# Per-slot completion semaphores for the streamed weight loads, and an ordered load of the broadcast B rows, in a fused Mamba and FFN block

A Trainium2 kernel in raw Bass, reviewed for correctness before it was run.

## The reference

~~~python
import numpy as np
import jax
import jax.numpy as jnp
def _softmax(x, axis=-1):
    return jax.nn.softmax(x, axis=axis)
def _gelu(x):
    return jax.nn.gelu(x, approximate=True)
def _silu(x):
    return jax.nn.silu(x)
def _sigmoid(x):
    return jax.nn.sigmoid(x)
def _layernorm(x, axis=-1, eps=1e-05):
    m = jnp.mean(x, axis=axis, keepdims=True)
    v = jnp.var(x, axis=axis, keepdims=True)
    return (x - m) / jnp.sqrt(v + eps)
def _scatter_add(tgt, idx, src, axis=0):
    return tgt.at[idx].add(src)
def _segment_sum(src, seg, n):
    return jax.ops.segment_sum(src, seg, n)
kernel_name = 'mk_prb_d1_jaxref_r8_7f5ccd'
def setup_inputs(seed: int=0):
    np.random.seed(seed)
    _w = jnp.asarray
    def _L0_attn_setup():
        import jax, jax.numpy as jnp
        import numpy as np
        H = 512
        D = 1024
        N = 16
        K = 4
        R = 32
        BATCH = 1
        L = 256
        EPS = 1e-06
        def _rmsnorm(x, w):
            return x * jax.lax.rsqrt(jnp.mean(x * x, axis=-1, keepdims=True) + EPS) * w
        key = jax.random.key(seed)
        ks = jax.random.split(key, 10)
        s = 0.02
        return {'hidden_states': jax.random.normal(ks[0], (BATCH, L, H), jnp.float32), 'W_in': jax.random.normal(ks[1], (2 * D, H), jnp.float32) * s, 'conv_w': jax.random.normal(ks[2], (D, K), jnp.float32) * s, 'conv_b': jax.random.normal(ks[3], (D,), jnp.float32) * s, 'Wx': jax.random.normal(ks[4], (R + 2 * N, D), jnp.float32) * s, 'dt_ln_w': jnp.ones((R,), jnp.float32), 'b_ln_w': jnp.ones((N,), jnp.float32), 'c_ln_w': jnp.ones((N,), jnp.float32), 'Wdt': jax.random.normal(ks[5], (D, R), jnp.float32) * s, 'dt_bias': jax.random.normal(ks[6], (D,), jnp.float32) * s, 'A': -jnp.exp(jax.random.normal(ks[7], (D, N), jnp.float32) * 0.5), 'D_param': jnp.ones((D,), jnp.float32), 'W_out': jax.random.normal(ks[8], (H, D), jnp.float32) * s}
    _L0_attn_in = _L0_attn_setup()
    def _L0_ffn_setup():
        import jax, jax.numpy as jnp
        import numpy as np
        HD, M = (512, 1792)
        key = jax.random.key(seed)
        k_x, k_g, k_u, k_d = jax.random.split(key, 4)
        scale = 1.0 / np.sqrt(HD)
        x = jax.random.normal(k_x, (4, 256, HD), dtype=jnp.float16)
        W_gate = jax.random.normal(k_g, (M, HD), dtype=jnp.float16) * jnp.float16(scale)
        W_up = jax.random.normal(k_u, (M, HD), dtype=jnp.float16) * jnp.float16(scale)
        W_down = jax.random.normal(k_d, (HD, M), dtype=jnp.float16) * jnp.float16(1.0 / np.sqrt(M))
        return {'x': x, 'W_gate': W_gate, 'W_up': W_up, 'W_down': W_down}
    _L0_ffn_in = _L0_ffn_setup()
    _d = {'L0_attn_hidden_states': _L0_attn_in['hidden_states'], 'L0_attn_W_in': _L0_attn_in['W_in'], 'L0_attn_conv_w': _L0_attn_in['conv_w'], 'L0_attn_conv_b': _L0_attn_in['conv_b'], 'L0_attn_Wx': _L0_attn_in['Wx'], 'L0_attn_dt_ln_w': _L0_attn_in['dt_ln_w'], 'L0_attn_b_ln_w': _L0_attn_in['b_ln_w'], 'L0_attn_c_ln_w': _L0_attn_in['c_ln_w'], 'L0_attn_Wdt': _L0_attn_in['Wdt'], 'L0_attn_dt_bias': _L0_attn_in['dt_bias'], 'L0_attn_A': _L0_attn_in['A'], 'L0_attn_D_param': _L0_attn_in['D_param'], 'L0_attn_W_out': _L0_attn_in['W_out'], 'L0_ffn_W_gate': _L0_ffn_in['W_gate'], 'L0_ffn_W_up': _L0_ffn_in['W_up'], 'L0_ffn_W_down': _L0_ffn_in['W_down']}
    _x0 = _d['L0_attn_hidden_states']
    _d['L0_attn_hidden_states'] = jax.random.normal(jax.random.fold_in(jax.random.key(seed), 1), (2, 1024, 512), dtype=_x0.dtype)
    del _x0
    return _d
def reference(L0_attn_hidden_states, L0_attn_W_in, L0_attn_conv_w, L0_attn_conv_b, L0_attn_Wx, L0_attn_dt_ln_w, L0_attn_b_ln_w, L0_attn_c_ln_w, L0_attn_Wdt, L0_attn_dt_bias, L0_attn_A, L0_attn_D_param, L0_attn_W_out, L0_ffn_W_gate, L0_ffn_W_up, L0_ffn_W_down):
    def _L0_attn_ref(hidden_states, W_in, conv_w, conv_b, Wx, dt_ln_w, b_ln_w, c_ln_w, Wdt, dt_bias, A, D_param, W_out):
        import jax, jax.numpy as jnp
        import numpy as np
        H = 512
        D = 1024
        N = 16
        K = 4
        R = 32
        BATCH = 1
        L = 256
        EPS = 1e-06
        def _rmsnorm(x, w):
            return x * jax.lax.rsqrt(jnp.mean(x * x, axis=-1, keepdims=True) + EPS) * w
        proj = hidden_states @ W_in.T
        u, gate = jnp.split(proj, 2, axis=-1)
        x = jnp.transpose(u, (0, 2, 1))
        x = jax.lax.conv_general_dilated(x, conv_w[:, None, :], window_strides=(1,), padding=[(K - 1, 0)], dimension_numbers=('NCH', 'OIH', 'NCH'), feature_group_count=D)
        u = jax.nn.silu(jnp.transpose(x, (0, 2, 1)) + conv_b)
        ssm_p = u @ Wx.T
        dt, Bm, Cm = jnp.split(ssm_p, [R, R + N], axis=-1)
        dt = _rmsnorm(dt, dt_ln_w)
        Bm = _rmsnorm(Bm, b_ln_w)
        Cm = _rmsnorm(Cm, c_ln_w)
        delta = jax.nn.softplus(dt @ Wdt.T + dt_bias)
        def step(state, xs):
            d_t, B_t, C_t, u_t = xs
            dA = jnp.exp(d_t[..., None] * A)
            state = dA * state + (d_t * u_t)[..., None] * B_t[:, None, :]
            y_t = jnp.einsum('bdn,bn->bd', state, C_t)
            return (state, y_t)
        init = jnp.zeros((hidden_states.shape[0], D, N), hidden_states.dtype)
        xs = (jnp.swapaxes(delta, 0, 1), jnp.swapaxes(Bm, 0, 1), jnp.swapaxes(Cm, 0, 1), jnp.swapaxes(u, 0, 1))
        _, ys = jax.lax.scan(step, init, xs)
        y = jnp.swapaxes(ys, 0, 1) + u * D_param
        y = y * jax.nn.silu(gate)
        return y @ W_out.T
    def _L0_ffn_ref(x, W_gate, W_up, W_down):
        import jax, jax.numpy as jnp
        import numpy as np
        HD, M = (512, 1792)
        gate = jnp.einsum('bsh,mh->bsm', x, W_gate)
        up = jnp.einsum('bsh,mh->bsm', x, W_up)
        h = jax.nn.silu(gate) * up
        out = jnp.einsum('bsm,hm->bsh', h, W_down)
        return out
    x = L0_attn_hidden_states
    xn = _layernorm(x, axis=-1)
    x = x + _L0_attn_ref(xn, L0_attn_W_in, L0_attn_conv_w, L0_attn_conv_b, L0_attn_Wx, L0_attn_dt_ln_w, L0_attn_b_ln_w, L0_attn_c_ln_w, L0_attn_Wdt, L0_attn_dt_bias, L0_attn_A, L0_attn_D_param, L0_attn_W_out) + _L0_ffn_ref(xn, L0_ffn_W_gate, L0_ffn_W_up, L0_ffn_W_down)
    return x
_drawn_inputs = setup_inputs
def setup_inputs(seed=0):
    import zlib
    import numpy as np
    out = dict(_drawn_inputs(seed))
    spreads = {'L0_attn_dt_ln_w': (1.0, 0.6),
     'L0_attn_b_ln_w': (1.0, 0.6),
     'L0_attn_c_ln_w': (1.0, 0.6),
     'L0_attn_D_param': (1.0, 0.6)}
    factors = {'L0_attn_W_in': 6.037,
     'L0_attn_conv_w': 6.165,
     'L0_attn_conv_b': 5.093,
     'L0_attn_Wx': 5.766,
     'L0_attn_Wdt': 8.0,
     'L0_attn_dt_bias': 8.0,
     'L0_attn_A': 8.0,
     'L0_attn_W_out': 5.241,
     'L0_ffn_W_gate': 3.441,
     'L0_ffn_W_up': 3.234,
     'L0_ffn_W_down': 3.234}
    for name, (base, spread) in spreads.items():
        noise = np.random.default_rng([zlib.crc32(name.encode()), seed]).standard_normal(out[name].shape)
        drawn = base * np.exp(spread * noise) if base else spread * noise
        out[name] = jnp.asarray(drawn.astype(out[name].dtype))
    for name, factor in factors.items():
        out[name] = (out[name] * factor).astype(out[name].dtype)
    return out
~~~

## The kernel before

This version failed with a semaphore race:

~~~text
SemaphoreRace: PE (I-2232) waits for semaphore $103 win_in >= 16, which can be met by SP (I-82) (incremented it to 16) and also by SP (I-83) (incremented it to 32): on hardware the wait may pass after either.
~~~

~~~python
from contextlib import ExitStack
import concourse.bass as bass
from concourse import mybir
F32 = mybir.dt.float32
F32R = mybir.dt.float32r
F16 = mybir.dt.float16
ALU = mybir.AluOpType
ACT = mybir.ActivationFunctionType
AX = mybir.AxisListType
P = 128
BATCH, SEQ, H = 2, 1024, 512
D, N, TAPS, R = 1024, 16, 4, 32
M = 1792
T = 512
HALVES = SEQ // T
CHUNKS = BATCH * HALVES
TT = T // P
HT = H // P
DT = D // P
MT = M // P
G = 2
GQ = DT // G
S = 2
ST = T // S
SB = ST // P
W = 2
K = MT // W
LN_EPS, RMS_EPS = 1e-5, 1e-6
SSM = R + 2 * N
def build(nc, x, w_in, conv_w, conv_b, w_x, dt_ln, b_ln, c_ln, w_dt, dt_bias, a_mat, d_par, w_out, w_gu, w_dn,
          b_rows, out):
    with ExitStack() as ctx:
        def sb(name, shape, dt=F32):
            return ctx.enter_context(nc.sbuf_tensor(name, shape, dt))
        def bank(name):
            return ctx.enter_context(nc.psum_tensor(name, [P, 512], F32))
        def sem(name):
            return ctx.enter_context(nc.semaphore(name))
        wdn = sb("wdn", [P, MT, H], F32R)
        wx = sb("wx", [P, DT, SSM])
        wdt = sb("wdt", [R, D])
        cw = sb("cw", [P, DT, TAPS])
        cb = sb("cb", [P, DT])
        dtb = sb("dtb", [P, DT])
        dpar = sb("dpar", [P, DT])
        amat = sb("amat", [P, DT, N])
        lnw = sb("lnw", [P, SSM])
        ident = sb("ident", [P, P])
        minus_half = sb("minus_half", [P, TT * 3])
        win = sb("win", [P, 2, 2, HT, P])
        wgu = sb("wgu", [P, W, 2, HT, P], F16)
        wout = sb("wout", [P, 2, H])
        brow = sb("brow", [P, 2, T])
        acc = sb("acc", [P, TT, H])
        xhi = sb("xhi", [P, HT, T], F16)
        xlo = sb("xlo", [P, HT, T], F16)
        u = sb("u", [P, DT, T])
        gate = sb("gate", [P, DT, T])
        delta = sb("delta", [P, DT, T])
        du = sb("du", [P, DT, T])
        yT = sb("yT", [P, TT, D])
        h = sb("h", [P, G, GQ, T])
        b = sb("b", [P, G, GQ, T])
        state = sb("state", [P, DT, N])
        carry = sb("carry", [P, DT, TAPS - 1])
        stats = sb("stats", [P, TT, 6])
        meanvar = sb("meanvar", [P, TT, 2])
        veps = sb("veps", [P, TT])
        rstd = sb("rstd", [P, TT])
        ss = sb("ss", [P, TT, SSM])
        sq = sb("sq", [P, TT, SSM])
        sw = sb("sw", [P, TT, SSM])
        ssn = sb("ssn", [P, TT, SSM])
        ms = sb("ms", [P, TT, 3])
        mse = sb("mse", [P, TT, 3])
        rms = sb("rms", [P, TT, 3])
        th = sb("th", [P, W, ST])
        v = sb("v", [P, W, ST])
        hf = sb("hf", [P, W, ST])
        hhi = sb("hhi", [P, W, ST], F32R)
        hlo = sb("hlo", [P, W, ST], F32R)
        xn = h[:, 0]
        xnT = h[:, 1]
        pre = b[:, :, :, :].rearrange("p g q t -> p (g q t)")
        UP = T + TAPS - 1
        upad = [pre[:, i * 516:i * 516 + UP] for i in range(2)]
        conv = [pre[:, 1032 + i * T:1032 + (i + 1) * T] for i in range(2)]
        ssT = pre[0:SSM, 2056:2056 + T]
        dtB = pre[0:R + N, 2568:2568 + T]
        y1 = [pre[:, i * T:(i + 1) * T] for i in range(2)]
        y2 = [pre[:, (2 + i) * T:(3 + i) * T] for i in range(2)]
        wdn16 = yT[:, :, :].rearrange("p t d -> p (t d)").bitcast(F16)[:, 0:MT * H]
        pA = [bank(f"pA{i}") for i in range(2)]
        pT = [bank(f"pT{i}") for i in range(2)]
        pG = [bank(f"pG{i}") for i in range(2)]
        pO = [bank(f"pO{i}") for i in range(2)]
        s_const, s_wdn16, s_x, s_win, s_gu, s_wo, s_brow = (sem(n) for n in (
            "consts_in", "wdn16_in", "x_in", "win_in", "gu_in", "wout_in", "brow_in"))
        s_brows, s_out = sem("b_rows_stored"), sem("out_stored")
        s_id0, s_ident, s_half, s_wdn = sem("ident_zero"), sem("ident_done"), sem("half_done"), sem("wdn_done")
        s_passed = sem("passed")
        s_zero, s_fresh = sem("yT_zero"), sem("carry_zero")
        s_stats, s_mv, s_veps, s_rstd, s_xn = (sem(n) for n in ("stats", "meanvar", "veps", "rstd", "xn"))
        s_xT, s_xcopy, s_xlo = sem("x_turned"), sem("x_copied"), sem("x_low")
        s_inproj, s_head, s_upad, s_tap, s_gate, s_conv, s_tail, s_u = (sem(n) for n in (
            "inproj", "upad_head", "upad_tile", "last_tap", "gate_done", "conv_done", "carry_kept", "u_done"))
        s_ssm, s_ssT, s_ssN, s_ss, s_ms, s_mse, s_rms, s_sw, s_ssn = (sem(n) for n in (
            "ssm", "ssT", "ss_turned", "ss", "mean_squares", "ms_eps", "rms", "ss_weighted", "ss_normed"))
        s_dtT, s_dtB = sem("dtB_turned"), sem("dtB")
        s_z, s_abs, s_relu, s_soft, s_delta, s_du = (sem(n) for n in (
            "z", "z_abs", "z_relu", "soft", "delta", "du"))
        s_b, s_state, s_exp, s_scan, s_hT, s_stt = (sem(n) for n in (
            "b_done", "state_kept", "exp_done", "scan_done", "h_turned", "y_added"))
        s_up, s_tanh, s_v, s_hf, s_hhi, s_hlo, s_down, s_ffn = (sem(n) for n in (
            "up_done", "tanh_done", "v_done", "hf_done", "hhi_done", "hlo_done", "down_done", "ffn_added"))
        s_yT, s_y1, s_y2, s_wout, s_final = (sem(n) for n in (
            "y_turned", "y_skip", "y_gated", "outproj", "final"))
        B0, SCAN0, STT0, FFN0 = 2 * G, 2, 2, W
        def per_chunk(c, count, i):
            return c * count + (i + 1)
        def per_n(c, n, count, i):
            return (c * N + n) * count + (i + 1)
        def unit(c, it, w):
            return c * (S * MT) + it * W + (w + 1)
        def states(c, bt, n, g):
            return per_n(c, n, G, g) + (bt + 1)
        def chunk_loops(eng, chunk, start=None):
            with eng.Fori(0, BATCH) as bt:
                if start:
                    start(bt)
                with eng.Fori(0, HALVES) as half:
                    chunk(bt * HALVES + half, bt)
        def scan_loops(step, after, eng):
            with eng.Fori(0, S) as s:
                step(s * K, s, 0, True, False)
                with eng.Fori(1, K - 1) as k:
                    step(s * K + k, s, k, False, False)
                step(s * K + (K - 1), s, K - 1, False, True)
                if after:
                    after(s)
            for n in range(S * K, N):
                step(n, None, None, False, False)
        def plain(eng):
            eng.sem_inc(s_passed, 1)
        ds = bass.ds
        consts = [(wx[:], w_x), (wdt[:], w_dt), (cw[:], conv_w), (cb[:], conv_b), (dtb[:], dt_bias),
                  (dpar[:], d_par), (amat[:], a_mat), (lnw[:, 0:R], dt_ln.partition_broadcast(P)),
                  (lnw[:, R:R + N], b_ln.partition_broadcast(P)), (lnw[:, R + N:SSM], c_ln.partition_broadcast(P))]
        block = ctx.enter_context(nc.Block())
        @block.sync
        def _(sp):
            sp.dma_start(wdn16, w_dn).then_inc(s_wdn16, 16)
            for tile, dram in consts:
                sp.dma_start(tile, dram).then_inc(s_const, 16)
            def chunk(c, bt):
                sp.dma_start(acc[:], x[c]).then_inc(s_x, 16)
                for j in range(DT):
                    if j >= 2:
                        sp.wait_ge(s_inproj, per_chunk(c, DT, j - 2))
                    sp.dma_start(win[:, j % 2], w_in[j]).then_inc(s_win, 16)
                for j in range(2):
                    sp.dma_start(wout[:, j], w_out[j]).then_inc(s_wo, 16)
                sp.wait_ge(s_dtB, c + 1)
                sp.dma_start(b_rows[c], dtB[R:R + N, :]).then_inc(s_brows, 16)
                sp.wait_ge(s_brows, (c + 1) * 16)
                plain(sp)
                def step(n, s, k, first, last):
                    sp.wait_ge(s_b, per_n(c, n, G, -G - 1) + B0)
                    sp.dma_start(brow[:, n % 2, :], b_rows[c, n].partition_broadcast(P)).then_inc(s_brow, 16)
                    if s is not None:
                        for w in range(W):
                            sp.wait_ge(s_up, unit(c, n, w) - W + FFN0)
                            sp.dma_start(wgu[:, w], w_gu[k * W + w]).then_inc(s_gu, 16)
                scan_loops(step, None, sp)
                for j in range(2, DT):
                    sp.wait_ge(s_wout, per_chunk(c, DT, j - 2))
                    sp.dma_start(wout[:, j % 2], w_out[j]).then_inc(s_wo, 16)
                sp.wait_ge(s_final, (c + 1) * TT)
                sp.dma_start(out[c], acc[:]).then_inc(s_out, 16)
                sp.wait_ge(s_out, (c + 1) * 16)
                plain(sp)
            chunk_loops(sp, chunk)
        @block.gpsimd
        def _(pool):
            pool.sem_inc(s_b, B0)
            pool.memset(ident[:], 0.0).then_inc(s_id0, 1)
            pool.memset(minus_half[:], -0.5).then_inc(s_half, 1)
            pool.wait_ge(s_id0, 1)
            pool.affine_select(out=ident[:], in_=ident[:], compare_op=ALU.not_equal, fill=1.0, base=0,
                               pattern=[[-1, P]], channel_multiplier=1).then_inc(s_ident, 1)
            pool.wait_ge(s_half, 1)
            pool.wait_ge(s_wdn, 1)
            def start(bt):
                pool.wait_ge(s_state, bt * (HALVES * N * G + 1))
                pool.wait_ge(s_tail, bt * (HALVES * DT))
                plain(pool)
                pool.memset(state[:], 0.0).then_inc(s_state, 1)
                pool.memset(carry[:], 0.0).then_inc(s_fresh, 1)
            def chunk(c, bt):
                pool.wait_ge(s_veps, c + 1)
                pool.tensor_tensor(rstd[:], veps[:], minus_half[:, 0:TT], ALU.pow).then_inc(s_rstd, 1)
                pool.memset(yT[:], 0.0).then_inc(s_zero, 1)
                pool.wait_ge(s_fresh, bt + 1)
                pool.wait_ge(s_tail, c * DT)
                for j in range(DT):
                    if j >= 2:
                        pool.wait_ge(s_conv, per_chunk(c, DT, j - 2) * (TAPS - 1))
                    plain(pool)
                    pool.tensor_copy(upad[j % 2][:, 0:TAPS - 1], carry[:, j]).then_inc(s_head, 1)
                    pool.wait_ge(s_head, per_chunk(c, DT, j))
                    pool.wait_ge(s_upad, per_chunk(c, DT, j))
                    plain(pool)
                    pool.tensor_copy(carry[:, j], upad[j % 2][:, T:UP]).then_inc(s_tail, 1)
                pool.wait_ge(s_mse, (c + 1) * 2)
                pool.tensor_tensor(rms[:].rearrange("p t k -> p (t k)"), mse[:].rearrange("p t k -> p (t k)"),
                                   minus_half[:], ALU.pow).then_inc(s_rms, 1)
                def make_b(n, g):
                    bn = brow[:, n % 2, :].unsqueeze(1).broadcast_to([P, GQ, T])
                    pool.tensor_tensor(b[:, g], du[:, g * GQ:(g + 1) * GQ], bn, ALU.mult).then_inc(s_b, 1)
                pool.wait_ge(s_du, (c + 1) * G)
                pool.wait_ge(s_brow, per_n(c, 0, 1, 0) * 16)
                for g in range(G):
                    make_b(0, g)
                def step(n, s, k, first, last):
                    more = s is not None or n < N - 1
                    if more:
                        pool.wait_ge(s_brow, per_n(c, n + 1, 1, 0) * 16)
                    for g in range(G):
                        pool.wait_ge(s_scan, per_n(c, n, DT, g * GQ + GQ - 1) + SCAN0)
                        plain(pool)
                        pool.tensor_copy(state[:, g * GQ:(g + 1) * GQ, ds(n, 1)],
                                         h[:, g, :, T - 1:T]).then_inc(s_state, 1)
                        if more:
                            make_b(n + 1, g)
                scan_loops(step, None, pool)
            chunk_loops(pool, chunk, start)
        @block.scalar
        def _(act):
            act.wait_ge(s_wdn16, 16)
            act.copy(wdn[:].rearrange("p m n -> p (m n)"), wdn16).then_inc(s_wdn, 1)
            act.wait_ge(s_const, 16 * len(consts))
            def chunk(c, bt):
                for k in range(HT):
                    act.wait_ge(s_xT, per_chunk(c, HT, k))
                    act.copy(xnT[:, k], pA[k % 2][:]).then_inc(s_xcopy, 1)
                    act.copy(xhi[:, k], pA[k % 2][:]).then_inc(s_xcopy, 1)
                def silu_u(j):
                    act.wait_ge(s_conv, per_chunk(c, DT, j) * (TAPS - 1))
                    act.activation(u[:, j], conv[j % 2], ACT.Silu).then_inc(s_u, 1)
                for j in range(DT):
                    act.wait_ge(s_inproj, per_chunk(c, DT, j))
                    if j >= 2:
                        act.wait_ge(s_tail, per_chunk(c, DT, j - 2))
                        act.wait_ge(s_conv, per_chunk(c, DT, j - 2) * (TAPS - 1))
                        act.wait_ge(s_u, per_chunk(c, DT, j - 2))
                    act.copy(upad[j % 2][:, TAPS - 1:UP], pO[j % 2][:]).then_inc(s_upad, 1)
                    act.activation(conv[j % 2], pO[j % 2][:], ACT.Identity, bias=cb[:, j:j + 1],
                                   scale=cw[:, j, TAPS - 1:TAPS]).then_inc(s_tap, 1)
                    act.activation(gate[:, j], pG[j % 2][:], ACT.Silu).then_inc(s_gate, 1)
                    if j >= 1:
                        silu_u(j - 1)
                silu_u(DT - 1)
                act.wait_ge(s_ssm, c + 1)
                act.copy(ssT, pT[0][0:SSM, :]).then_inc(s_ssT, 1)
                act.wait_ge(s_ssN, c + 1)
                act.copy(ss[:].rearrange("p t k -> p (t k)"), pT[1][:, 0:TT * SSM]).then_inc(s_ss, 1)
                act.activation(sq[:].rearrange("p t k -> p (t k)"), pT[1][:, 0:TT * SSM],
                               ACT.Square).then_inc(s_ss, 1)
                act.wait_ge(s_dtT, c + 1)
                act.copy(dtB, pT[0][0:R + N, :]).then_inc(s_dtB, 1)
                for j in range(DT):
                    act.wait_ge(s_z, per_chunk(c, DT, j))
                    act.activation(delta[:, j], pA[j % 2][:], ACT.Abs, bias=dtb[:, j:j + 1]).then_inc(s_abs, 1)
                for g in range(G):
                    act.wait_ge(s_abs, per_chunk(c, DT, g * GQ + GQ - 1))
                    act.activation(delta[:, g * GQ:(g + 1) * GQ], delta[:, g * GQ:(g + 1) * GQ], ACT.Exp,
                                   scale=-1.0).then_inc(s_soft, 1)
                for g in range(G):
                    act.wait_ge(s_soft, per_chunk(c, 2 * G, g))
                    act.activation(delta[:, g * GQ:(g + 1) * GQ], delta[:, g * GQ:(g + 1) * GQ], ACT.Ln,
                                   bias=1.0).then_inc(s_soft, 1)
                act.wait_ge(s_delta, (c + 1) * G)
                def step(n, s, k, first, last):
                    for j in range(DT):
                        act.wait_ge(s_scan, per_n(c, n, DT, j - 2) + SCAN0)
                        act.activation(pA[j % 2][:], delta[:, j], ACT.Exp,
                                       scale=amat[:, j, ds(n, 1)]).then_inc(s_exp, 1)
                    if s is not None:
                        for w in range(W):
                            act.wait_ge(s_up, unit(c, n, w) + FFN0)
                            act.activation(th[:, w], pG[w][:, 0:ST], ACT.Tanh, scale=0.5).then_inc(s_tanh, 1)
                        for w in range(W):
                            act.wait_ge(s_hf, unit(c, n, w) + FFN0)
                            act.wait_ge(s_down, unit(c, n, w) - W + FFN0)
                            act.copy(hhi[:, w], hf[:, w]).then_inc(s_hhi, 1)
                scan_loops(step, None, act)
            chunk_loops(act, chunk)
        @block.vector
        def _(dve):
            dve.sem_inc(s_scan, SCAN0)
            dve.sem_inc(s_stt, STT0)
            dve.sem_inc(s_hf, FFN0)
            dve.wait_ge(s_const, 16 * len(consts))
            def chunk(c, bt):
                dve.wait_ge(s_x, (c + 1) * 16)
                for t in range(TT):
                    dve.bn_stats(stats[:, t], acc[:, t]).then_inc(s_stats, 1)
                for t in range(TT):
                    dve.wait_ge(s_stats, per_chunk(c, TT, t))
                    plain(dve)
                    dve.bn_aggr(meanvar[:, t], stats[:, t]).then_inc(s_mv, 1)
                dve.wait_ge(s_mv, (c + 1) * TT)
                dve.tensor_scalar(veps[:], meanvar[:, :, 1], LN_EPS, None, ALU.add).then_inc(s_veps, 1)
                dve.wait_ge(s_rstd, c + 1)
                for t in range(TT):
                    dve.tensor_scalar(xn[:, t], acc[:, t], meanvar[:, t, 0:1], rstd[:, t:t + 1],
                                      ALU.subtract, ALU.mult).then_inc(s_xn, 1)
                for k in range(HT):
                    dve.wait_ge(s_xcopy, per_chunk(c, HT, k) * 2)
                    dve.tensor_tensor(xlo[:, k], xnT[:, k], xhi[:, k], ALU.subtract).then_inc(s_xlo, 1)
                for j in range(DT):
                    dve.wait_ge(s_head, per_chunk(c, DT, j))
                    dve.wait_ge(s_tap, per_chunk(c, DT, j))
                    for i in range(TAPS - 1):
                        if i:
                            dve.wait_ge(s_conv, per_chunk(c, DT, j - 1) * (TAPS - 1) + i)
                        dve.scalar_tensor_tensor(conv[j % 2], upad[j % 2][:, i:i + T], cw[:, j, i:i + 1],
                                                 conv[j % 2], ALU.mult, ALU.add).then_inc(s_conv, 1)
                dve.wait_ge(s_ss, (c + 1) * 2)
                parts = [(0, R), (R, R + N), (R + N, SSM)]
                for i, (lo, hi) in enumerate(parts):
                    dve.tensor_reduce(ms[:, :, i:i + 1], sq[:, :, lo:hi], AX.X, ALU.add).then_inc(s_ms, 1)
                dve.tensor_tensor(sw[:], ss[:], lnw[:].unsqueeze(1).broadcast_to([P, TT, SSM]),
                                  ALU.mult).then_inc(s_sw, 1)
                dve.wait_ge(s_ms, (c + 1) * 3)
                dve.tensor_scalar(mse[:, :, 0:1], ms[:, :, 0:1], 1.0 / R, RMS_EPS, ALU.mult, ALU.add).then_inc(s_mse, 1)
                dve.tensor_scalar(mse[:, :, 1:3], ms[:, :, 1:3], 1.0 / N, RMS_EPS, ALU.mult, ALU.add).then_inc(s_mse, 1)
                dve.wait_ge(s_rms, c + 1)
                dve.wait_ge(s_sw, c + 1)
                for i, (lo, hi) in enumerate(parts):
                    dve.tensor_tensor(ssn[:, :, lo:hi], sw[:, :, lo:hi],
                                      rms[:, :, i:i + 1].broadcast_to([P, TT, hi - lo]), ALU.mult).then_inc(s_ssn, 1)
                for j in range(DT):
                    dve.wait_ge(s_z, per_chunk(c, DT, j))
                    dve.tensor_scalar(du[:, j], pA[j % 2][:], dtb[:, j:j + 1], 0.0, ALU.add, ALU.max).then_inc(s_relu, 1)
                for g in range(G):
                    js = slice(g * GQ, (g + 1) * GQ)
                    dve.wait_ge(s_relu, (c + 1) * DT)
                    dve.wait_ge(s_soft, per_chunk(c, 2 * G, G + g))
                    dve.tensor_tensor(delta[:, js], delta[:, js], du[:, js], ALU.add).then_inc(s_delta, 1)
                    dve.wait_ge(s_delta, per_chunk(c, G, g))
                    dve.tensor_tensor(du[:, js], delta[:, js], u[:, js], ALU.mult).then_inc(s_du, 1)
                dve.wait_ge(s_zero, c + 1)
                plain(dve)
                def scan(n, g):
                    dve.wait_ge(s_b, per_n(c, n, G, g) + B0)
                    dve.wait_ge(s_state, states(c, bt, n, g - G))
                    for q in range(GQ):
                        j = g * GQ + q
                        dve.wait_ge(s_exp, per_n(c, n, DT, j))
                        dve.tensor_tensor_scan(h[:, g, q], pA[j % 2][:], b[:, g, q], state[:, j, ds(n, 1)],
                                               ALU.mult, ALU.add).then_inc(s_scan, 1)
                def add_y(n, g):
                    for t in range(TT):
                        i = g * TT + t
                        dve.wait_ge(s_hT, per_n(c, n, G * TT, i))
                        dve.scalar_tensor_tensor(yT[:, t, g * 512:(g + 1) * 512], pT[i % 2][:],
                                                 ssn[:, t, ds(n + (R + N), 1)], yT[:, t, g * 512:(g + 1) * 512],
                                                 ALU.mult, ALU.add).then_inc(s_stt, 1)
                def step(n, s, k, first, last):
                    for g in range(G):
                        scan(n, g)
                    add_y(n, 0)
                    if s is not None:
                        for w in range(W):
                            dve.wait_ge(s_tanh, unit(c, n, w))
                            dve.scalar_tensor_tensor(v[:, w], th[:, w], 1.0, pG[w][:, ST:2 * ST],
                                                     ALU.add, ALU.mult).then_inc(s_v, 1)
                        for w in range(W):
                            dve.wait_ge(s_v, unit(c, n, w))
                            dve.scalar_tensor_tensor(hf[:, w], pG[w][:, 0:ST], 0.5, v[:, w],
                                                     ALU.mult, ALU.mult).then_inc(s_hf, 1)
                    add_y(n, 1)
                    if s is not None:
                        for w in range(W):
                            dve.wait_ge(s_hhi, unit(c, n, w))
                            dve.tensor_tensor(hlo[:, w], hf[:, w], hhi[:, w].bitcast(F32),
                                              ALU.subtract).then_inc(s_hlo, 1)
                def add_ffn(s):
                    dve.wait_ge(s_down, unit(c, s * K + (K - 1), W - 1) + FFN0)
                    for t in range(SB):
                        dve.tensor_tensor(acc[:, ds(s * SB + t, 1)].squeeze(1), acc[:, ds(s * SB + t, 1)].squeeze(1),
                                          pO[t][:], ALU.add).then_inc(s_ffn, 1)
                scan_loops(step, add_ffn, dve)
                for j in range(DT):
                    dve.wait_ge(s_yT, per_chunk(c, DT, j))
                    dve.scalar_tensor_tensor(y1[j % 2], u[:, j], dpar[:, j:j + 1], pT[j % 2][:],
                                             ALU.mult, ALU.add).then_inc(s_y1, 1)
                    dve.wait_ge(s_y1, per_chunk(c, DT, j))
                    if j >= 2:
                        dve.wait_ge(s_wout, per_chunk(c, DT, j - 2))
                    dve.tensor_tensor(y2[j % 2], y1[j % 2], gate[:, j], ALU.mult).then_inc(s_y2, 1)
                dve.wait_ge(s_wout, (c + 1) * DT)
                dve.wait_ge(s_ffn, (c + 1) * S * SB)
                for t in range(TT):
                    dve.tensor_tensor(acc[:, t], acc[:, t], (pO + pA)[t][:], ALU.add).then_inc(s_final, 1)
            chunk_loops(dve, chunk)
        @block.tensor
        def _(pe):
            pe.sem_inc(s_up, FFN0)
            pe.sem_inc(s_down, FFN0)
            pe.wait_ge(s_const, 16 * len(consts))
            pe.wait_ge(s_ident, 1)
            pe.wait_ge(s_wdn, 1)
            def chunk(c, bt):
                pe.wait_ge(s_xn, (c + 1) * TT)
                for k in range(HT):
                    if k >= 2:
                        pe.wait_ge(s_xcopy, per_chunk(c, HT, k - 2) * 2)
                    for t in range(TT):
                        last = pe.transpose(pA[k % 2][:, t * P:(t + 1) * P], xn[:, t, k * P:(k + 1) * P], ident[:])
                    last.then_inc(s_xT, 1)
                pe.wait_ge(s_xcopy, (c + 1) * HT * 2)
                def ssm(j):
                    pe.wait_ge(s_u, per_chunk(c, DT, j))
                    return pe.matmul(pT[0][0:SSM, :], wx[:, j], u[:, j], start=(j == 0), stop=(j == DT - 1))
                for j in range(DT):
                    pe.wait_ge(s_win, per_chunk(c, DT, j) * 16)
                    if j >= 2:
                        pe.wait_ge(s_gate, per_chunk(c, DT, j - 2))
                        pe.wait_ge(s_tap, per_chunk(c, DT, j - 2))
                    for part, bank_ in ((0, pO[j % 2]), (1, pG[j % 2])):
                        for k in range(HT):
                            last = pe.matmul(bank_[:], win[:, j % 2, part, k], xnT[:, k],
                                             start=(k == 0), stop=(k == HT - 1))
                    last.then_inc(s_inproj, 1)
                    if j >= 2:
                        ssm(j - 2)
                ssm(DT - 2)
                ssm(DT - 1).then_inc(s_ssm, 1)
                pe.wait_ge(s_ssT, c + 1)
                plain(pe)
                for t in range(TT):
                    last = pe.transpose(pT[1][:, t * SSM:(t + 1) * SSM], ssT[:, t * P:(t + 1) * P],
                                        ident[0:SSM, 0:SSM])
                last.then_inc(s_ssN, 1)
                pe.wait_ge(s_ssn, (c + 1) * 3)
                plain(pe)
                for t in range(TT):
                    last = pe.transpose(pT[0][0:R + N, t * P:(t + 1) * P], ssn[:, t, 0:R + N], ident[:])
                last.then_inc(s_dtT, 1)
                pe.wait_ge(s_dtB, c + 1)
                for j in range(DT):
                    if j >= 2:
                        pe.wait_ge(s_abs, per_chunk(c, DT, j - 2))
                        pe.wait_ge(s_relu, per_chunk(c, DT, j - 2))
                    pe.matmul(pA[j % 2][:], wdt[:, j * P:(j + 1) * P], dtB[0:R, :],
                              start=True, stop=True).then_inc(s_z, 1)
                pe.wait_ge(s_xlo, (c + 1) * HT)
                plain(pe)
                def turn_h(n, g):
                    pe.wait_ge(s_scan, per_n(c, n, DT, g * GQ + GQ - 1) + SCAN0)
                    for t in range(TT):
                        i = g * TT + t
                        pe.wait_ge(s_stt, per_n(c, n, G * TT, i - 2) + STT0)
                        for q in range(GQ):
                            last = pe.transpose(pT[i % 2][:, q * P:(q + 1) * P],
                                                h[:, g, q, t * P:(t + 1) * P], ident[:])
                        last.then_inc(s_hT, 1)
                def up(n, s, w):
                    pe.wait_ge(s_gu, unit(c, n, w) * 16)
                    pe.wait_ge(s_hf, unit(c, n, w) - W + FFN0)
                    for part in range(2):
                        for k in range(HT):
                            for xx in (xhi, xlo):
                                last = pe.matmul(pG[w][:, part * ST:(part + 1) * ST], wgu[:, w, part, k],
                                                 xx[:, k, ds(s * ST, ST)], start=(k == 0 and xx is xhi),
                                                 stop=(k == HT - 1 and xx is xlo))
                    last.then_inc(s_up, 1)
                def down(n, k, w, first, last_):
                    pe.wait_ge(s_hlo, unit(c, n, w))
                    for t in range(SB):
                        for hh in (hhi, hlo):
                            last = pe.matmul(pO[t][:], hh[:, w, t * P:(t + 1) * P],
                                             wdn[:, ds(k * W + w, 1)].squeeze(1),
                                             start=(first and w == 0 and hh is hhi),
                                             stop=(last_ and w == W - 1 and hh is hlo))
                    last.then_inc(s_down, 1)
                def step(n, s, k, first, last):
                    if s is not None:
                        for w in range(W):
                            up(n, s, w)
                    for g in range(G):
                        turn_h(n, g)
                    if s is not None:
                        if first:
                            pe.wait_ge(s_ffn, c * (S * SB) + s * SB)
                        for w in range(W):
                            down(n, k, w, first, last)
                scan_loops(step, None, pe)
                def turn_y(j):
                    if j >= 2:
                        pe.wait_ge(s_y1, per_chunk(c, DT, j - 2))
                    for t in range(TT):
                        last = pe.transpose(pT[j % 2][:, t * P:(t + 1) * P], yT[:, t, j * P:(j + 1) * P], ident[:])
                    last.then_inc(s_yT, 1)
                def project(j):
                    pe.wait_ge(s_wo, per_chunk(c, DT, j) * 16)
                    pe.wait_ge(s_y2, per_chunk(c, DT, j))
                    for t in range(TT):
                        last = pe.matmul((pO + pA)[t][:], y2[j % 2][:, t * P:(t + 1) * P], wout[:, j % 2],
                                         start=(j == 0), stop=(j == DT - 1))
                    last.then_inc(s_wout, 1)
                pe.wait_ge(s_stt, per_n(c, N - 1, DT, DT - 1) + STT0)
                pe.wait_ge(s_ffn, (c + 1) * (S * SB))
                for j in range(DT):
                    turn_y(j)
                    if j >= 1:
                        project(j - 1)
                project(DT - 1)
            chunk_loops(pe, chunk)
def kernel(**inputs):
    import numpy as np
    import concourse.bacc as bacc
    from concourse.bass_utils import run_bass_kernel_spmd as run
    a = {k.replace("L0_", ""): np.asarray(v) for k, v in inputs.items()}
    def tiles(w, n):
        return w.reshape(n, P, -1).transpose(1, 0, 2)
    w_in = a["attn_W_in"].reshape(2, DT, P, HT, P).transpose(1, 4, 0, 3, 2)
    w_gu = np.stack([a["ffn_W_gate"], a["ffn_W_up"]]).reshape(2, MT, P, HT, P).transpose(1, 4, 0, 3, 2)
    arrays = {
        "x": a["attn_hidden_states"].reshape(CHUNKS, TT, P, H).transpose(0, 2, 1, 3),
        "w_in": w_in,
        "conv_w": tiles(a["attn_conv_w"], DT),
        "conv_b": a["attn_conv_b"].reshape(DT, P).T,
        "w_x": tiles(a["attn_Wx"].T, DT),
        "dt_ln": a["attn_dt_ln_w"], "b_ln": a["attn_b_ln_w"], "c_ln": a["attn_c_ln_w"],
        "w_dt": a["attn_Wdt"].T,
        "dt_bias": a["attn_dt_bias"].reshape(DT, P).T,
        "a_mat": tiles(a["attn_A"], DT),
        "d_par": a["attn_D_param"].reshape(DT, P).T,
        "w_out": a["attn_W_out"].T.reshape(DT, P, H),
        "w_gu": w_gu,
        "w_dn": tiles(a["ffn_W_down"].T, MT).reshape(P, MT * H),
    }
    arrays = {k: np.ascontiguousarray(v) for k, v in arrays.items()}
    nc = bacc.Bacc("TRN2", target_bir_lowering=False, num_devices=1)
    aps = {k: nc.dram_tensor(k, v.shape, mybir.dt.from_np(v.dtype), kind="ExternalInput").ap()
           for k, v in arrays.items()}
    aps["b_rows"] = nc.dram_tensor("b_rows", (CHUNKS, N, T), F32, kind="Internal").ap()
    aps["out"] = nc.dram_tensor("out", (CHUNKS, P, TT, H), F32, kind="ExternalOutput").ap()
    build(nc, **aps)
    got = run(nc, [arrays], core_ids=[0]).results[0]["out"]
    return got.transpose(0, 2, 1, 3).reshape(BATCH, SEQ, H)
~~~

## The change

The kernel runs LayerNorm, a Mamba selective scan and a gated FFN over four chunks of 512 tokens in raw Bass, with the FFN matmuls interleaved into the scan steps. The revision gives each half of the double-buffered `win`, `wgu` and `wout` tiles its own DMA semaphore, so a wait counts only the loads into the half that it guards. The B-row load keeps its single semaphore, and the Sync engine waits for the previous row to land before it issues the next. PE's waits are recounted to match.

~~~diff
--- before.py
+++ after.py
@@ -93,10 +93,10 @@
         pA = [bank(f"pA{i}") for i in range(2)]
         pT = [bank(f"pT{i}") for i in range(2)]
         pG = [bank(f"pG{i}") for i in range(2)]
         pO = [bank(f"pO{i}") for i in range(2)]
-        s_const, s_wdn16, s_x, s_win, s_gu, s_wo, s_brow = (sem(n) for n in (
-            "consts_in", "wdn16_in", "x_in", "win_in", "gu_in", "wout_in", "brow_in"))
+        s_const, s_wdn16, s_x, s_brow = (sem(n) for n in ("consts_in", "wdn16_in", "x_in", "brow_in"))
+        s_win, s_gu, s_wo = ([sem(f"{n}{i}") for i in range(2)] for n in ("win_in", "gu_in", "wout_in"))
         s_brows, s_out = sem("b_rows_stored"), sem("out_stored")
         s_id0, s_ident, s_half, s_wdn = sem("ident_zero"), sem("ident_done"), sem("half_done"), sem("wdn_done")
         s_passed = sem("passed")
         s_zero, s_fresh = sem("yT_zero"), sem("carry_zero")
@@ -156,26 +156,27 @@
                 sp.dma_start(acc[:], x[c]).then_inc(s_x, 16)
                 for j in range(DT):
                     if j >= 2:
                         sp.wait_ge(s_inproj, per_chunk(c, DT, j - 2))
-                    sp.dma_start(win[:, j % 2], w_in[j]).then_inc(s_win, 16)
+                    sp.dma_start(win[:, j % 2], w_in[j]).then_inc(s_win[j % 2], 16)
                 for j in range(2):
-                    sp.dma_start(wout[:, j], w_out[j]).then_inc(s_wo, 16)
+                    sp.dma_start(wout[:, j], w_out[j]).then_inc(s_wo[j], 16)
                 sp.wait_ge(s_dtB, c + 1)
                 sp.dma_start(b_rows[c], dtB[R:R + N, :]).then_inc(s_brows, 16)
                 sp.wait_ge(s_brows, (c + 1) * 16)
                 plain(sp)
                 def step(n, s, k, first, last):
                     sp.wait_ge(s_b, per_n(c, n, G, -G - 1) + B0)
+                    sp.wait_ge(s_brow, per_n(c, n, 1, -1) * 16)
                     sp.dma_start(brow[:, n % 2, :], b_rows[c, n].partition_broadcast(P)).then_inc(s_brow, 16)
                     if s is not None:
                         for w in range(W):
                             sp.wait_ge(s_up, unit(c, n, w) - W + FFN0)
-                            sp.dma_start(wgu[:, w], w_gu[k * W + w]).then_inc(s_gu, 16)
+                            sp.dma_start(wgu[:, w], w_gu[k * W + w]).then_inc(s_gu[w], 16)
                 scan_loops(step, None, sp)
                 for j in range(2, DT):
                     sp.wait_ge(s_wout, per_chunk(c, DT, j - 2))
-                    sp.dma_start(wout[:, j % 2], w_out[j]).then_inc(s_wo, 16)
+                    sp.dma_start(wout[:, j % 2], w_out[j]).then_inc(s_wo[j % 2], 16)
                 sp.wait_ge(s_final, (c + 1) * TT)
                 sp.dma_start(out[c], acc[:]).then_inc(s_out, 16)
                 sp.wait_ge(s_out, (c + 1) * 16)
                 plain(sp)
@@ -424,9 +425,9 @@
                 def ssm(j):
                     pe.wait_ge(s_u, per_chunk(c, DT, j))
                     return pe.matmul(pT[0][0:SSM, :], wx[:, j], u[:, j], start=(j == 0), stop=(j == DT - 1))
                 for j in range(DT):
-                    pe.wait_ge(s_win, per_chunk(c, DT, j) * 16)
+                    pe.wait_ge(s_win[j % 2], per_chunk(c, DT // 2, j // 2) * 16)
                     if j >= 2:
                         pe.wait_ge(s_gate, per_chunk(c, DT, j - 2))
                         pe.wait_ge(s_tap, per_chunk(c, DT, j - 2))
                     for part, bank_ in ((0, pO[j % 2]), (1, pG[j % 2])):
@@ -467,9 +468,9 @@
                             last = pe.transpose(pT[i % 2][:, q * P:(q + 1) * P],
                                                 h[:, g, q, t * P:(t + 1) * P], ident[:])
                         last.then_inc(s_hT, 1)
                 def up(n, s, w):
-                    pe.wait_ge(s_gu, unit(c, n, w) * 16)
+                    pe.wait_ge(s_gu[w], (c * (S * K) + n + 1) * 16)
                     pe.wait_ge(s_hf, unit(c, n, w) - W + FFN0)
                     for part in range(2):
                         for k in range(HT):
                             for xx in (xhi, xlo):
@@ -504,9 +505,9 @@
                     for t in range(TT):
                         last = pe.transpose(pT[j % 2][:, t * P:(t + 1) * P], yT[:, t, j * P:(j + 1) * P], ident[:])
                     last.then_inc(s_yT, 1)
                 def project(j):
-                    pe.wait_ge(s_wo, per_chunk(c, DT, j) * 16)
+                    pe.wait_ge(s_wo[j % 2], per_chunk(c, DT // 2, j // 2) * 16)
                     pe.wait_ge(s_y2, per_chunk(c, DT, j))
                     for t in range(TT):
                         last = pe.matmul((pO + pA)[t][:], y2[j % 2][:, t * P:(t + 1) * P], wout[:, j % 2],
                                          start=(j == 0), stop=(j == DT - 1))
~~~

## The check

The check is the build for the chip, then a run in the instruction-level simulator with its race detector on. The run must end, and the outputs must be finite and agree with the reference within bounds. The ways it can end:

A. it passes
B. a data race: two accesses to the same memory (SBUF, PSUM or DRAM) that nothing orders, a PSUM bank conflict among them
C. a semaphore race: a wait that different increments can meet, or an increment or clear that is not ordered with a wait and can change what the wait sees
D. deadlock or hang: instructions wait on each other for ever, whether the build finds the cycle, the simulator stops, or the run times out
E. NaN or inf turns up in an output or on the way
F. wrong values: finite, but they differ from the reference by more than the check allows
G. a read of memory that was never written or still holds another tile's data, or an access out of bounds
H. the build refuses the kernel: no space, an operand or instruction that the hardware rules do not allow, or a check of the builder such as low-precision accumulation
I. the chip stops the program with an error

## The review, before the run

**Split semaphores.** Each parity of `s_win` receives four loads per chunk. PE waits for `per_chunk(c, DT // 2, j // 2) * 16`, which is 16, 32, 48, 64 in chunk 0 and 80 at the start of chunk 1. The load for `j` is issued after `s_inproj` for `j - 2`, so PE has already passed its earlier wait on that semaphore. Across chunks, SP waits for `s_final` and `s_out` first.

`s_wo[j % 2]` has the same count. Loads 0 and 1 go out at chunk start, and each later one waits for `s_wout` of `j - 2`. At most one load per semaphore is open.

`s_gu[w]` receives one load per FFN step, S*K = 14 per chunk. PE waits for `(c * (S * K) + n + 1) * 16`, which reaches 896. The load at `n` waits for `s_up >= unit(c, n, w) - W + FFN0`. With the initial 2, that means `up(n-1, w)` has finished, at the chunk boundary too.

**brow.** SP now waits for `(c*16 + n) * 16` before load `n`, so increments on `s_brow` are strictly ordered. Load `n+1` may still be issued before Pool has waited for load `n`. Pool's `>=` wait nevertheless implies that load `n` landed. Slot reuse is covered by `s_b`: load `n` needs `make_b(n-2)` finished for both groups.

**Other DMA semaphores.** `s_const` is waited for only at its full 160. `s_x`, `s_brows` and `s_out` carry one DMA per chunk, each consumed before the next. Each compute semaphore that is waited on has one incrementing engine; `s_passed` has no waiter.

**Deadlock.** PE's `up(n)` needs `hf(n-1)`, and `down(n)` needs `hlo(n)`. ACT's `hhi(n)` needs `hf(n)` and `down(n-1)`. SP's `brow(n+1)` sits behind `wgu(n)`, which needs `up(n-1)`. Each of these dependencies goes back to an earlier step or an earlier place in the same step. The new `s_brow` wait depends only on a DMA already issued.

**Reused SBUF.**
- `h` holds `xn`/`xnT`, then scan output. `s_hT` and `s_state` guard rewrites between steps; `s_rstd`, later in Pool's order, covers the last state copy at a chunk boundary.
- `b` holds `upad`, `conv`, `ssT` and `dtB`. `make_b(0, g)` waits for `s_du` and `s_brow`; the latter follows SP's wait on `s_brows`.
- `yT` holds the fp16 down weights until `s_wdn`; later memsets follow `s_veps`, behind the last projection.
- `y1(j)` cannot overtake `y2(j-2)`, because `turn_y(j)` follows `project(j-2)` on PE.

**PSUM.** `pT` is paced by `s_stt`, `pG` by `s_hf`, `pO` by `s_ffn`, and scan use of `pA` by `s_exp`/`s_scan`. The two column groups in `pG[w]` run one after the other, so the second start flag clears no open sum.

The place that deserves least trust is the softplus stage. ACT's `ACT.Abs` and DVE's `ALU.add, ALU.max` both read `pA[j % 2]` after the same `s_z`, with nothing ordering them. The Trainium skill's "PSUM — Partial Sum Buffer" counts two engines reading one bank and quadrant together as a collision. These are two reads of unchanged data, so an ordinary race rule accepts them, but a strict bank rule would object.

**Shapes and numerics.** DVE's taps use `upad` columns 0 to 513, and the carry takes 512 to 514. C sits at column 48 of `ssn`. `w_gu[k*W+w]` pairs with `wdn[k*W+w]`. Softplus uses the stable form, and the FFN splits activations into high and low parts. `state`, `carry` and `yT` are cleared before use. SBUF is near 203,000 bytes per partition, under the limit of about 208 KiB. Three extra semaphores make 71.

The earlier run stopped at PE's first `win_in` wait, so everything later is unproven by execution. That leaves some risk despite clean counts.

A 0.63, B 0.13, C 0.09, D 0.03, E 0.01, F 0.05, G 0.02, H 0.03, I 0.01

Forecast: A

## The result

The version failed with a data race.

~~~text
PsumBankConflict: PSUM bank conflict (core 0): Activation READ(pA0) and the earlier DVE READ(pA0) both use PSUM bank 0, partitions 0-31, and nothing orders them: the earlier instruction is DVE instruction #51 and engine Activation is only synchronized with DVE instructions through #50. Two engines may not access one 2048-byte PSUM bank within the same 32-partition quadrant at the same time, reads included and whether or not their bytes overlap (here partitions 0-127 on DVE and 0-127 on Activation): the bank is one single-ported RAM per partition and the hardware does not arbitrate. On trn2 the NEFF runs to completion and NRT reports TRAINIUM_NC_ERROR_TYPE_PSUM_COLLISION (NRT_EXEC_COMPLETED_WITH_ERR, code 1004), a colliding read can return corrupted data and a colliding Activation or DVE write is mostly dropped; measured for every pairing of a PE write, an Activation read or write and a DVE read or write in one block, clean across quadrants and across banks. Order the two with a semaphore wait, or put them on different banks. (neuron-cc's scheduler fences such pairs, in a pass concourse does not run; Tile serializes the accesses to each PSUM bank.)
Prior Instruction I-1461 : DVE TensorScalarPtr wait:S[z]>=R[DVE_tmp_1323] out=[dt.float32@du_set:[[4096, 128], [1, 512]]] in=[dt.float32@pA0_set:[[512, 128], [1, 512]], dt.float32@dtb_set:[[8, 128], [1, 1]], 0] op0=AluOpType.add reverse0=False op1=AluOpType.max reverse1=False apply_transpose=False is_tensor_scalar_addr=False is_scalar_tensor_tensor=False is_tensor_tensor_scan=False negate_second_output=False  update:S[z_relu]++1
Current Instruction I-805 : ACT Activation wait:S[z]>=R[Activation_tmp_697] out=[dt.float32@delta_set:[[4096, 128], [1, 512]]] in=[dt.float32@pA0_set:[[512, 128], [1, 512]], dt.float32@dtb_set:[[8, 128], [1, 1]], 1, 0] func=ActivationFunctionType.Abs  update:S[z_abs]++1
~~~

## The repair

A later version passed the same check. Against the failing version:

~~~diff
--- before.py
+++ after.py
@@ -166,7 +166,9 @@
                 plain(sp)
                 def step(n, s, k, first, last):
                     sp.wait_ge(s_b, per_n(c, n, G, -G - 1) + B0)
+                    plain(sp)
                     sp.wait_ge(s_brow, per_n(c, n, 1, -1) * 16)
+                    plain(sp)
                     sp.dma_start(brow[:, n % 2, :], b_rows[c, n].partition_broadcast(P)).then_inc(s_brow, 16)
                     if s is not None:
                         for w in range(W):
@@ -270,7 +272,7 @@
                 act.wait_ge(s_dtT, c + 1)
                 act.copy(dtB, pT[0][0:R + N, :]).then_inc(s_dtB, 1)
                 for j in range(DT):
-                    act.wait_ge(s_z, per_chunk(c, DT, j))
+                    act.wait_ge(s_relu, per_chunk(c, DT, j))
                     act.activation(delta[:, j], pA[j % 2][:], ACT.Abs, bias=dtb[:, j:j + 1]).then_inc(s_abs, 1)
                 for g in range(G):
                     act.wait_ge(s_abs, per_chunk(c, DT, g * GQ + GQ - 1))
~~~

## Which parts matter

Each of these was run through the same check:

- only the part of the repair at lines 169 to 170 (from `sp.wait_ge(s_brow, per_n(c, n, 1, -1) * 16)`) of the failing version: failed with a data race, as before
- only the part of the repair at lines 273 to 273 (from `act.wait_ge(s_z, per_chunk(c, DT, j))`) of the failing version: passed the check

## Why

The fault is in the softplus stage. PE writes z for row-tile `j` into `pA[j % 2]` and signals `s_z`. Two engines wait for the same signal and then read the same bank.

On ACT:

`act.wait_ge(s_z, per_chunk(c, DT, j))`
`act.activation(delta[:, j], pA[j % 2][:], ACT.Abs, bias=dtb[:, j:j + 1]).then_inc(s_abs, 1)`

On DVE, after its own `dve.wait_ge(s_z, per_chunk(c, DT, j))`:

`dve.tensor_scalar(du[:, j], pA[j % 2][:], dtb[:, j:j + 1], 0.0, ALU.add, ALU.max).then_inc(s_relu, 1)`

Both are ordered after the matmul, but neither is ordered against the other. The waits on `s_abs` and `s_relu` in PE's loop keep PE from overwriting the bank while a reader still needs it. They put no edge between the two readers of one tile. The tool reports exactly this pair: an Activation with `func=ActivationFunctionType.Abs` and a DVE TensorScalarPtr with add and max, both waiting on `S[z]`, both on bank 0, both over partitions 0-127.

The numbers in the message fit chunk 0, `j = 0`. Count DVE's data instructions from the start and leave out semaphore operations:
- 4 `bn_stats`, 4 `bn_aggr`, 1 for `veps`, 4 for `xn` and 4 for `xlo` make 17.
- 8 × 3 convolution taps bring it to 41.
- 3 `tensor_reduce`, 1 for `sw`, 2 for `mse` and 3 for `ssn` bring it to 50.
- The first softplus `tensor_scalar` is 51.

ACT is synchronised with DVE through #50 because PE waits for `s_ssn` before the transposes that lead, by way of `s_dtT` and `s_dtB`, to `s_z`. That chain ends at the last `ssn` write, one instruction short. Leaving semaphore operations out of the count is an inference from this fit.

The fault is older than the change. Both softplus lines are the same in the earlier version, whose run stopped at PE's wait on `win_in`. Once the semaphores were split, the simulator got as far as the softplus.

The cure is one line: ACT's wait becomes `act.wait_ge(s_relu, per_chunk(c, DT, j))`. DVE raises `s_relu` to that count only after its read of tile `j`, and it had itself waited for `s_z`, so the new wait also implies that the matmul is done. The next DVE read of the same bank, tile `j + 2`, comes after a matmul that waits for both `s_abs` and `s_relu` of tile `j`. Every pair of reads on one bank is then ordered. This removes the overlap rather than silencing the check. It adds no cycle, since DVE's read of tile `j` never waits for ACT's read of tile `j`.

The runs of the parts decide the rest. The ACT line alone passed. The two `plain(sp)` lines around the `s_brow` wait, alone, failed with a data race as before. They have nothing to do with this fault and were not needed for the check. What they were meant to do is not settled, nor is the time lost by making ACT follow DVE, which nothing shown measures.

## On a chip

It would very probably do harm on a chip. The Trainium skill's "PSUM — Partial Sum Buffer" reports a ScalarE read against a VectorE read on one bank and quadrant raising `PSUM_COLLISION` (status 1004), mostly with wrong data for the readers, and the tool message says the same. Here one `s_z` increment releases both engines, so overlap is likely, but this kernel was not run on a chip.

## The review in hindsight

The review found the cause and then set it aside. It named the softplus stage as the place that deserves least trust, quoted both readers, said that nothing orders them, and cited the rule that two reads count as a collision. The step that went wrong is "These are two reads of unchanged data, so an ordinary race rule accepts them, but a strict bank rule would object." It assumed that the check would apply the ordinary rule, gave B 0.13 and forecast A.

Nothing supported that assumption. The description of case B names a PSUM bank conflict as one kind of data race, and the page that the review itself cited says reads against reads are included. With no semaphore between ACT's `Abs` and DVE's `tensor_scalar`, the finding already met that rule.

The code also showed that this pair was an exception. Elsewhere the kernel orders ACT and DVE on a shared bank: DVE waits for `s_exp` before it reads `pA` in the scan, ACT waits for `s_scan` before it writes that bank again, and DVE waits for `s_tanh` before it reads `pG[w]`. The softplus is the place where both engines start from one signal.

The counting of the split semaphores held up. With the one-line repair of the softplus, those semaphores passed the check as written.

## What to carry to other kernels

For each PSUM bank and 32-partition quadrant, list every engine that touches it between two writes, and require an order, such as a semaphore edge, between each pair of different engines, two readers included. Two consumers on different engines that wait on the same producer semaphore get no order between them from that wait; chaining one behind the other's completion, as `s_relu` does here, supplies it. When a change removes the fault that stopped an earlier run, review the code past that point as code that has never been run.
